# Pairing the second expert products on the tensor engine, with a deeper hidden ring and an in-place first layer norm

A Trainium2 kernel in raw Bass, reviewed for correctness before it was run.

## The reference

~~~python
import numpy as np
import jax
import jax.numpy as jnp
def _softmax(x, axis=-1):
    return jax.nn.softmax(x, axis=axis)
def _gelu(x):
    return jax.nn.gelu(x, approximate=True)
def _silu(x):
    return jax.nn.silu(x)
def _sigmoid(x):
    return jax.nn.sigmoid(x)
def _layernorm(x, axis=-1, eps=1e-05):
    m = jnp.mean(x, axis=axis, keepdims=True)
    v = jnp.var(x, axis=axis, keepdims=True)
    return (x - m) / jnp.sqrt(v + eps)
def _scatter_add(tgt, idx, src, axis=0):
    return tgt.at[idx].add(src)
def _segment_sum(src, seg, n):
    return jax.ops.segment_sum(src, seg, n)
kernel_name = 'mk_metaformer_d1_conv_nchw256_r4_8d0fac'
def setup_inputs(seed: int=0):
    np.random.seed(seed)
    _w = jnp.asarray
    def _rec_inputs():
        import jax
        import jax.numpy as jnp
        _gk = jax.random.key(seed)
        x = -0.0002928 + 1 * jax.random.normal(jax.random.fold_in(_gk, 1), (4, 64, 16, 16), jnp.float32)
        return x
    x = _rec_inputs()
    def _L0_conv_setup():
        import jax, jax.numpy as jnp
        import numpy as np
        K_SIZE = 3
        STRIDE = 1
        DIL = 1
        PAD = (K_SIZE - 1) // 2 * DIL
        OFF_PAD = (K_SIZE - 1) // 2
        KK = K_SIZE * K_SIZE
        def _bilinear_sample(x, ys, xs):
            B, C, H, W = x.shape
            _, K, Ho, Wo = ys.shape
            y0 = jnp.floor(ys)
            x0 = jnp.floor(xs)
            y1, x1 = (y0 + 1.0, x0 + 1.0)
            wy1 = ys - y0
            wy0 = 1.0 - wy1
            wx1 = xs - x0
            wx0 = 1.0 - wx1
            x_flat = x.reshape(B, C, H * W)
            def gather_term(yi, xi, wt):
                valid = (yi >= 0) & (yi < H) & (xi >= 0) & (xi < W)
                yc = jnp.clip(yi, 0, H - 1).astype(jnp.int32)
                xc = jnp.clip(xi, 0, W - 1).astype(jnp.int32)
                idx = (yc * W + xc).reshape(B, -1)
                g = jax.vmap(lambda xf, i: xf[:, i])(x_flat, idx)
                w = (wt * valid.astype(wt.dtype)).reshape(B, 1, -1)
                return g * w
            out = gather_term(y0, x0, wy0 * wx0) + gather_term(y0, x1, wy0 * wx1) + gather_term(y1, x0, wy1 * wx0) + gather_term(y1, x1, wy1 * wx1)
            return out.reshape(B, C, K, Ho, Wo)
        def _dcn_v2(x, w_off, b_off, w_dcn):
            B, C, H, W = x.shape
            om = jax.lax.conv_general_dilated(x, w_off, (STRIDE, STRIDE), [(OFF_PAD, OFF_PAD)] * 2, dimension_numbers=('NCHW', 'OIHW', 'NCHW')) + b_off[None, :, None, None]
            offset = om[:, :2 * KK]
            mask = jax.nn.sigmoid(om[:, 2 * KK:])
            Ho, Wo = (offset.shape[2], offset.shape[3])
            off = offset.reshape(B, KK, 2, Ho, Wo)
            off_y, off_x = (off[:, :, 0], off[:, :, 1])
            kh = (jnp.arange(KK) // K_SIZE).astype(jnp.float32)
            kw = (jnp.arange(KK) % K_SIZE).astype(jnp.float32)
            py = (jnp.arange(Ho) * STRIDE - PAD).astype(jnp.float32)
            px = (jnp.arange(Wo) * STRIDE - PAD).astype(jnp.float32)
            ys = py[None, None, :, None] + (kh * DIL)[None, :, None, None] + off_y
            xs = px[None, None, None, :] + (kw * DIL)[None, :, None, None] + off_x
            sampled = _bilinear_sample(x, ys, xs)
            sampled = sampled * mask[:, None]
            w = w_dcn.reshape(w_dcn.shape[0], C, KK)
            return jnp.einsum('bckhw,ock->bohw', sampled, w)
        key = jax.random.key(seed)
        k1, k2, k3, k4 = jax.random.split(key, 4)
        B, C, H, W = (4, 64, 16, 16)
        O = 64
        x = jax.random.normal(k1, (B, C, H, W), jnp.float32)
        w_off = jax.random.normal(k2, (3 * KK, C, K_SIZE, K_SIZE), jnp.float32) * 0.01
        b_off = jax.random.normal(k3, (3 * KK,), jnp.float32) * 0.01
        w_dcn = jax.random.normal(k4, (O, C, K_SIZE, K_SIZE), jnp.float32) * (1.0 / np.sqrt(C * KK))
        return {'x': x, 'w_off': w_off, 'b_off': b_off, 'w_dcn': w_dcn}
    _L0_conv_all = _L0_conv_setup()
    _L0_conv_in = {k: v for k, v in _L0_conv_all.items() if k in ('w_off', 'b_off', 'w_dcn')}
    del _L0_conv_all
    def _L0_ffn_setup():
        import jax, jax.numpy as jnp
        import numpy as np
        TOP_K = 2
        key = jax.random.key(seed)
        ks = jax.random.split(key, 4)
        B, L, D, H, E = (8, 1024, 64, 256, 8)
        s = 0.02
        return {'x': jax.random.normal(ks[0], (B, L, D), jnp.float32), 'Wg': jax.random.normal(ks[1], (D, E), jnp.float32) * s, 'bg': jnp.zeros((E,), jnp.float32), 'W1': jax.random.normal(ks[2], (E, D, H), jnp.float32) * s, 'b1': jnp.zeros((E, H), jnp.float32), 'W2': jax.random.normal(ks[3], (E, H, D), jnp.float32) * s, 'b2': jnp.zeros((E, D), jnp.float32)}
    _L0_ffn_all = _L0_ffn_setup()
    _L0_ffn_in = {k: v for k, v in _L0_ffn_all.items() if k in ('Wg', 'bg', 'W1', 'b1', 'W2', 'b2')}
    del _L0_ffn_all
    return {'x': x, 'L0_conv_w_off': _L0_conv_in['w_off'], 'L0_conv_b_off': _L0_conv_in['b_off'], 'L0_conv_w_dcn': _L0_conv_in['w_dcn'], 'L0_ffn_Wg': _L0_ffn_in['Wg'], 'L0_ffn_bg': _L0_ffn_in['bg'], 'L0_ffn_W1': _L0_ffn_in['W1'], 'L0_ffn_b1': _L0_ffn_in['b1'], 'L0_ffn_W2': _L0_ffn_in['W2'], 'L0_ffn_b2': _L0_ffn_in['b2']}
def reference(x, L0_conv_w_off, L0_conv_b_off, L0_conv_w_dcn, L0_ffn_Wg, L0_ffn_bg, L0_ffn_W1, L0_ffn_b1, L0_ffn_W2, L0_ffn_b2):
    import jax
    import jax.numpy as jnp
    def _L0_conv_ref(x, w_off, b_off, w_dcn):
        import jax, jax.numpy as jnp
        import numpy as np
        K_SIZE = 3
        STRIDE = 1
        DIL = 1
        PAD = (K_SIZE - 1) // 2 * DIL
        OFF_PAD = (K_SIZE - 1) // 2
        KK = K_SIZE * K_SIZE
        def _bilinear_sample(x, ys, xs):
            B, C, H, W = x.shape
            _, K, Ho, Wo = ys.shape
            y0 = jnp.floor(ys)
            x0 = jnp.floor(xs)
            y1, x1 = (y0 + 1.0, x0 + 1.0)
            wy1 = ys - y0
            wy0 = 1.0 - wy1
            wx1 = xs - x0
            wx0 = 1.0 - wx1
            x_flat = x.reshape(B, C, H * W)
            def gather_term(yi, xi, wt):
                valid = (yi >= 0) & (yi < H) & (xi >= 0) & (xi < W)
                yc = jnp.clip(yi, 0, H - 1).astype(jnp.int32)
                xc = jnp.clip(xi, 0, W - 1).astype(jnp.int32)
                idx = (yc * W + xc).reshape(B, -1)
                g = jax.vmap(lambda xf, i: xf[:, i])(x_flat, idx)
                w = (wt * valid.astype(wt.dtype)).reshape(B, 1, -1)
                return g * w
            out = gather_term(y0, x0, wy0 * wx0) + gather_term(y0, x1, wy0 * wx1) + gather_term(y1, x0, wy1 * wx0) + gather_term(y1, x1, wy1 * wx1)
            return out.reshape(B, C, K, Ho, Wo)
        def _dcn_v2(x, w_off, b_off, w_dcn):
            B, C, H, W = x.shape
            om = jax.lax.conv_general_dilated(x, w_off, (STRIDE, STRIDE), [(OFF_PAD, OFF_PAD)] * 2, dimension_numbers=('NCHW', 'OIHW', 'NCHW')) + b_off[None, :, None, None]
            offset = om[:, :2 * KK]
            mask = jax.nn.sigmoid(om[:, 2 * KK:])
            Ho, Wo = (offset.shape[2], offset.shape[3])
            off = offset.reshape(B, KK, 2, Ho, Wo)
            off_y, off_x = (off[:, :, 0], off[:, :, 1])
            kh = (jnp.arange(KK) // K_SIZE).astype(jnp.float32)
            kw = (jnp.arange(KK) % K_SIZE).astype(jnp.float32)
            py = (jnp.arange(Ho) * STRIDE - PAD).astype(jnp.float32)
            px = (jnp.arange(Wo) * STRIDE - PAD).astype(jnp.float32)
            ys = py[None, None, :, None] + (kh * DIL)[None, :, None, None] + off_y
            xs = px[None, None, None, :] + (kw * DIL)[None, :, None, None] + off_x
            sampled = _bilinear_sample(x, ys, xs)
            sampled = sampled * mask[:, None]
            w = w_dcn.reshape(w_dcn.shape[0], C, KK)
            return jnp.einsum('bckhw,ock->bohw', sampled, w)
        return _dcn_v2(x, w_off, b_off, w_dcn)
    def _L0_ffn_ref(x, Wg, bg, W1, b1, W2, b2):
        import jax, jax.numpy as jnp
        import numpy as np
        TOP_K = 2
        B, L, D = x.shape
        E = W1.shape[0]
        xf = x.reshape(-1, D)
        gate_logits = xf @ Wg + bg
        top_w, top_i = jax.lax.top_k(gate_logits, TOP_K)
        top_w = jax.nn.softmax(top_w, axis=-1)
        w_dense = jnp.sum(jax.nn.one_hot(top_i, E, dtype=xf.dtype) * top_w[..., None], axis=1)
        out = jnp.zeros_like(xf)
        for e in range(E):
            h = jax.nn.gelu(xf @ W1[e] + b1[e], approximate=False)
            out = out + w_dense[:, e:e + 1] * (h @ W2[e] + b2[e])
        return out.reshape(B, L, D)
    def _gn(v, G=32, eps=1e-05):
        B_, C_, H_, W_ = v.shape
        g = v.reshape(B_, G, C_ // G, H_, W_)
        m = jnp.mean(g, axis=(2, 3, 4), keepdims=True)
        s = jnp.var(g, axis=(2, 3, 4), keepdims=True)
        return ((g - m) / jnp.sqrt(s + eps)).reshape(v.shape)
    def _ln_c(v, eps=1e-06):
        m = jnp.mean(v, axis=1, keepdims=True)
        s = jnp.var(v, axis=1, keepdims=True)
        return (v - m) / jnp.sqrt(s + eps)
    def _ln_t(v, eps=1e-05):
        m = jnp.mean(v, axis=-1, keepdims=True)
        s = jnp.var(v, axis=-1, keepdims=True)
        return (v - m) / jnp.sqrt(s + eps)
    def _to_tokens(v):
        B_, C_, H_, W_ = v.shape
        return v.reshape(B_, C_, H_ * W_).transpose(0, 2, 1)
    def _from_tokens(t, like):
        B_, C_, H_, W_ = like.shape
        return t.transpose(0, 2, 1).reshape(B_, C_, H_, W_)
    x = x + _L0_conv_ref(_ln_c(x), L0_conv_w_off, L0_conv_b_off, L0_conv_w_dcn)
    t = _to_tokens(x)
    t = t + _L0_ffn_ref(_ln_t(t), L0_ffn_Wg, L0_ffn_bg, L0_ffn_W1, L0_ffn_b1, L0_ffn_W2, L0_ffn_b2)
    x = _from_tokens(t, x)
    return x
_drawn_inputs = setup_inputs
def setup_inputs(seed=0):
    import zlib
    import numpy as np
    out = dict(_drawn_inputs(seed))
    spreads = {'L0_ffn_bg': (0.0, 0.1), 'L0_ffn_b1': (0.0, 0.711), 'L0_ffn_b2': (0.0, 0.1)}
    factors = {'L0_conv_b_off': 8.0, 'L0_ffn_W1': 3.224, 'L0_ffn_W2': 2.67}
    for name, (base, spread) in spreads.items():
        noise = np.random.default_rng([zlib.crc32(name.encode()), seed]).standard_normal(out[name].shape)
        drawn = base * np.exp(spread * noise) if base else spread * noise
        out[name] = jnp.asarray(drawn.astype(out[name].dtype))
    for name, factor in factors.items():
        out[name] = (out[name] * factor).astype(out[name].dtype)
    return out
~~~

## The kernel before

This version passed the check below.

Parts that the change does not touch are left out, as marked.

~~~python
from contextlib import ExitStack
import concourse.bass as bass
from concourse import mybir
F32 = mybir.dt.float32
F32R = mybir.dt.float32r
I32 = mybir.dt.int32
U32 = mybir.dt.uint32
ACT = mybir.ActivationFunctionType
ALU = mybir.AluOpType
P = 128
NB, C, H, W = 4, 64, 16, 16
HW = H * W
NT = HW // P
KS = 3
TAPS = KS * KS
OM = 3 * TAPS
O = 64
E, HID = 8, 256
HC = HID // P
PAIRS = E // 2
ST = HW // P
RPT = P // W
HP, WP = H + 2, W + 2
GROUP = 3
UNITS = TAPS // GROUP
SLOTS = NB * TAPS
TAP_BEATS = 4
BEATS = TAP_BEATS * TAPS
W1_CHUNKS = 2
V_PIECES = [(st, lo, n) for st in range(ST) for lo, n in ((0, 5), (5, 4))]
LN_C_EPS, LN_T_EPS = 1e-6, 1e-5
AT_RING, A_RING, H_RING = 4, 6, 3
T_WIDE = 12
LAG = 1
WARM = 10
WARM_TAPS = 8
PE_AT = dict(tap=0, sample=8, conv=(-27, -32, -31, -32), om=(-23, -28, -27, -28), value=(-15, -21, -17, -17),
             t1=(43, 47, 47, 51), stack=(54, 54, 54, 58), gate=(58, 59, 58, 62), logits=(60, 66, 60, 64),
             weights=(70, 71, 70, 76), spread0=(74, 74, 74, 81), spread1=(77, 78, 81, 83), xn=(-31, -33, -34, -33),
             fold=(110, 110, 114, 97))
ACT_AT = dict(hi=0, hats=(-11, -20, -20, -20), conv=(-26, -30, -30, -31), value=(-17, -23, -17, -19),
              half=(37, 39, 40, 40), stack=(54, 54, 54, 58), gate=(58, 56, 56, 61), tanh=(64, 66, 64, 70),
              weights=(69, 70, 70, 75), spread0=(73, 74, 74, 79), spread1=(77, 79, 78, 83), pad=(-42, -34, -35, -34))
DVE_AT = dict(lo=4, positions=(-18, -24, -24, -24), value=(-13, -19, -14, -15),
              product=(0, 0, 0, -12, -13, -14, -12, -13, -14, -12, -13, -14, -6, -7, -8, -6, -7, -8, -12, -13, -14,
                  -7, -14, -15, -13, -8, -9, -9, -3, -10, -7, -8, -9, -7, -8, -13), residual=(41, 41, 40, 41),
              stats=(46, 44, 44, 48), norm=(48, 51, 51, 55), top=(60, 64, 64, 68), gates=(64, 66, 66, 70),
              xn=(-34, -36, -39, -36), fin=(111, 111, 111, 98), spread0=(75, 75, 75, 79), spread1=(79, 79, 79, 83))
POOL_AT = dict(dist=(-19, -28, -28, -28), haty=(-12, -19, -19, -15), product=(3, 5, 3, 3, 3, 3, 3, 3, 3, 3, 3, -1),
               rstd=(42, 41, 40, 45))
SETUP_AT = dict(w1_hi0=11, w1_hi1=29, w1_lo0=40, w1_lo1=41, sel=31, v0_0=3, v0_1=6, v0_2=1, v0_3=1)
VALUE_STEP = 6
FFN_AT = [[67, 74, 77, 83, 88, 93, 97, 105],
# ... lines 54 to 56 left out
POOL_TILES = [(1,), (0, 1), (1,), (0, 1), (0, 1), (1,), (0, 1), (0, 1), (0, 1), (0, 1), (0, 1), (0, 1)]
W1_POOL = [True, False]
LAST_BEAT = BEATS * (NB - 1) + FFN_AT[-1][-1]
def due(beat, offset, first=0):
    offsets = (offset,) * NB if isinstance(offset, int) else offset
    return [b for b in range(first, NB) if BEATS * b + offsets[b] == beat]
# ... lines 63 to 67 left out
def pieces_due(beat, offset):
    offsets = (offset,) * NB if isinstance(offset, int) else offset
    return [(b, piece) for b in range(1, NB) for piece in range(len(V_PIECES))
            if BEATS * b + offsets[b] + VALUE_STEP * piece == beat]
def units_due(beat, offset):
    offsets = (offset,) * NB * UNITS if isinstance(offset, int) else offset
    return [u for u in range(1, NB * UNITS) if TAP_BEATS * GROUP * (u - 1) + offsets[u] == beat]
def products_due(beat, offset):
    offsets = (offset,) * SLOTS if isinstance(offset, int) else offset
    return [slot for slot in range(GROUP, SLOTS) if TAP_BEATS * slot + offsets[slot] == beat]
def on_pool(u, j):
    return j in POOL_TILES[u]
def made(slot, pool):
    if slot < GROUP:
        return slot + 1
    if pool:
        return GROUP + sum(on_pool(u, j) for u in range(1, slot // GROUP + 1) for j in range(NT))
    return GROUP + sum(not on_pool(t // GROUP, j) for t in range(GROUP, slot + 1) for j in range(NT))
def first_products(beat):
    return [(b, e) for b in range(NB) for e in range(E) if BEATS * b + FFN_AT[b][e] == beat]
def second_products(beat):
    def through(s):
        first = sum(BEATS * b + FFN_AT[b][e] <= s for b in range(NB) for e in range(E))
        return first if s == LAST_BEAT else max(0, first - LAG)
    return [divmod(n, E) for n in range(through(beat - 1), through(beat))]
def metaformer_kernel(nc, x_tok, x_ch, w_off, b_off, w_dcn, wg, bg, w1, b1, w2, b2, out):
    ctx = ExitStack()
    with ctx:
        def sb(name, shape, dt=F32):
            return ctx.enter_context(nc.sbuf_tensor(name, shape, dt))
        def ps(name):
            return ctx.enter_context(nc.psum_tensor(name, [P, 512], F32))
        def sem(name):
            return ctx.enter_context(nc.semaphore(name))
        xt = sb("xt", [P, NB * NT, C])
        xc = sb("xc", [C, NB, HW])
        woff_raw = sb("woff_raw", [P, TAPS, OM])
        wdcn_raw = sb("wdcn_raw", [P, TAPS, O])
        w1_raw = sb("w1_raw", [P, E // 2, HID])
        w1_half_hi = sb("w1_half_hi", [P, E // 2, HID], F32R)
# ... lines 108 to 110 left out
        bg_bc = sb("bg_bc", [P, E])
        b1_col = sb("b1_col", [P, E * HC])
        b2_col = sb("b2_col", [P, PAIRS])
        w2_sb = sb("w2_sb", [P, E, HC, O])
        woff = sb("woff", [P, TAPS, 2 * OM], F32R)
        wdcn_hi = sb("wdcn_hi", [P, TAPS, O], F32R)
# ... lines 117 to 121 left out
        fold = sb("fold", [P, O])
        sel_f = sb("sel_f", [2 * E, PAIRS, 2, O])
        sel = sb("sel", [2 * E, PAIRS, 2 * O], F32R)
        grid = sb("grid", [P, W])
        eight = sb("eight", [P, E])
        power = sb("power", [P, NB * NT])
        pidx = sb("pidx", [P, 1], I32)
        prow_i = sb("prow_i", [P, 1], I32)
        pcol_i = sb("pcol_i", [P, 1], I32)
        prow = sb("prow", [P, 1])
        pcol = sb("pcol", [P, 1])
        tapyx = sb("tapyx", [P, 2 * TAPS])
        base = sb("base", [P, NT, OM])
        st1 = sb("st1", [P, NB * NT, 6])
        mv1 = sb("mv1", [P, NB * NT, 2])
        ve1 = sb("ve1", [P, NB * NT])
        rs1 = sb("rs1", [P, NB * NT])
        xn1 = sb("xn1", [P, NB * NT, C])
        xn1_hl = sb("xn1_hl", [P, NB * NT, 2 * C], F32R)
        xpad = sb("xpad", [P, NB, HP, WP], F32R)
        xflat = sb("xflat", [P, NB, HW], F32R)
        om_sb = sb("om_sb", [2 * OM, 2, HW])
        pos_a = sb("pos_a", [P, NT, OM])
        pos = sb("pos", [P, 2, NT, OM])
        tanh_m = sb("tanh_m", [P, 2, NT, TAPS])
        mask = sb("mask", [P, 2, NT, TAPS])
        dist = sb("dist", [P, NT, 2 * TAPS, W])
        adist = sb("adist", [P, NT, 2 * TAPS, W])
        hats = sb("hats", [P, 2, NT, 2 * TAPS, W])
        haty = sb("haty", [P, 2, NT, TAPS, W])
        at = sb("at", [P, AT_RING, NT, GROUP, HW])
        a_hi = sb("a_hi", [P, A_RING, ST, HW], F32R)
        a_lo = sb("a_lo", [P, A_RING, ST, HW], F32R)
        v_hl = sb("v_hl", [P, NB, ST, TAPS, 2 * O], F32R)
        c1 = sb("c1", [O, 2, HW])
# ... lines 157 to 190 left out
        Y_BANKS = [[bank_y] * PAIRS] * (NB - 2) + [[bank_y, bank_p] * 2, [bank_y, bank_p, *bank_t]]
# ... lines 192 to 218 left out
        CONSTS = 8
        block = ctx.enter_context(nc.Block())
        @block.sync
        def _(sp):
            sp.dma_start(xt[:, 0:NT, :], x_tok[:, 0:NT, :]).then_inc(ld_xt0, 16)
            sp.dma_start(xt[:, NT:, :], x_tok[:, NT:, :]).then_inc(ld_xt1, 16)
            sp.dma_start(boff_bc[:, :], b_off.partition_broadcast(P)).then_inc(ld_boff, 16)
            for half in range(2):
                sp.dma_start(wdcn_raw[half * C:(half + 1) * C, :, :], w_dcn).then_inc(ld_wdcn, 16)
            for half in range(2):
                sp.dma_start(wg_raw[half * C:(half + 1) * C, :], wg).then_inc(ld_wg, 16)
            sp.dma_start(w1_raw[:, :, :], w1).then_inc(ld_w1, 16)
            sp.dma_start(xc[:, :, :], x_ch).then_inc(ld_xc, 16)
            sp.dma_start(bg_bc[:, :], bg.partition_broadcast(P)).then_inc(ld_bias, 16)
            sp.dma_start(b1_col[:, :], b1).then_inc(ld_bias, 16)
            sp.dma_start(b2_col[:, :], b2).then_inc(ld_bias, 16)
            sp.dma_start(w2_sb[:, :, :, :], w2).then_inc(ld_w2, 16)
            for dst, part, ready in ((w1_hi, w1_half_hi, w1_hi_ready), (w1_lo, w1_half_lo, w1_lo_ready)):
                sp.wait_ge(ready, W1_CHUNKS)
                for half in range(2):
                    for rows in range(2):
                        sp.dma_start(dst[rows * C:(rows + 1) * C, half * E // 2:(half + 1) * E // 2, :].bitcast(F32),
                                     part[half * C:(half + 1) * C, :, :].bitcast(F32)).then_inc(w1_copied, 16)
            for b in range(NB):
                sp.wait_ge(fin_ready, b + 1)
# ... lines 244 to 246 left out
        def _(pool):
# ... lines 248 to 266 left out
            for i, row in enumerate((0, -E)):
                pool.wait_ge(pool_chain, i + 1)
                pool.affine_select(out=sel_f[:, :, :, :], in_=sel_f[:, :, :, :], compare_op=ALU.not_equal, fill=1.0,
                                   base=row, pattern=[[-2, PAIRS], [-1, 2], [0, O]], channel_multiplier=1).then_inc(pool_chain, 1)
            pool.wait_ge(wdcn_hi_ready, 1)
            pool.tensor_tensor(wdcn_lo[:, :, :], wdcn_raw[:, :, :], wdcn_hi[:, :, :].bitcast(F32), ALU.subtract).then_inc(wdcn_ready, 1)
            rstd(var1, ve1[:, NT:], rs1[:, NT:], 2, rstd1)
            def product(u, taps=(0, GROUP)):
# ... lines 275 to 281 left out
                if u >= AT_RING:
                    pool.wait_ge(tap_T, GROUP * (u - AT_RING + 1))
                k0, k1 = (g * GROUP + k for k in taps)
                shape = [P, k1 - k0, H, W]
# ... lines 286 to 297 left out
            pool.tensor_tensor(haty[:, 0, 1, :, :], hats[:, 0, 1, 0:TAPS, :],
                               mask[:, 0, 1, :].unsqueeze(2).broadcast_to([P, TAPS, H]), ALU.mult).then_inc(hats0_ready[1], 1)
            for k in range(GROUP):
                product(0, (k, k + 1))
# ... lines 302 to 310 left out
            def masked_hats(b):
                pool.wait_ge(tanh_done, b + 1)
                pool.tensor_scalar(mask[:, b % 2, :, :], tanh_m[:, b % 2, :, :], 0.5, 0.5, ALU.mult, ALU.add).then_inc(mask_ready, 1)
                pool.wait_ge(mask_ready, b + 1)
                pool.wait_ge(hats_ready, b + 1)
                pool.tensor_tensor(haty[:, b % 2, :, :, :], hats[:, b % 2, :, 0:TAPS, :],
                                   mask[:, b % 2, :, :].unsqueeze(3).broadcast_to([P, NT, TAPS, H]), ALU.mult).then_inc(haty_ready, 1)
            for beat in range(LAST_BEAT + 1):
                for b in due(beat, POOL_AT["haty"], 1):
                    masked_hats(b)
                for b in due(beat, POOL_AT["dist"], 1):
                    distances(b)
                for u in units_due(beat, POOL_AT["product"]):
                    product(u)
                for i in setup_due(beat, "w1_lo"):
                    if W1_POOL[i]:
                        pool.wait_ge(w1_hi_ready, i + 1)
                        es = slice(i * E // 2 // W1_CHUNKS, (i + 1) * E // 2 // W1_CHUNKS)
                        pool.tensor_tensor(w1_half_lo[:, es, :], w1_raw[:, es, :], w1_half_hi[:, es, :].bitcast(F32), ALU.subtract).then_inc(w1_lo_ready, 1)
                for b in due(beat, POOL_AT["rstd"]):
                    rstd(var2, ve2[:, b % 2, :], rs2[:, b % 2, :], b + 1, rstd2)
                for b, e in second_products(beat):
                    j = e // 2
                    if e % 2 == 1 and 0 < j < PAIRS - (b == NB - 1):
                        pool.wait_ge(tmp_ready, PAIRS * b + j + 1)
                        if j > 1:
                            pool.wait_ge(ya_ready, (PAIRS - 1) * b + j - 1)
                        elif b > 0:
                            pool.wait_ge(fold_done, b)
                        prev = tmp[:, 0, :] if j == 1 else ya[:, j - 2, :]
                        pool.tensor_tensor(ya[:, j - 1, :], prev, tmp[:, j, :], ALU.add).then_inc(ya_ready, 1)
        @block.scalar
        def _(act):
            for half in range(2):
                act.dma_start(woff_raw[half * C:(half + 1) * C, :, :], w_off).then_inc(ld_woff, 16)
            act.wait_ge(pool_const, 3)
            act.activation(tanh_d[:, 0:1], power[:, 0:1], ACT.Gelu).then_inc(act_chain, 1)
            chain = [1]
            def chained(ins):
                chain[0] += 1
                ins.then_inc(act_chain, 1)
                act.wait_ge(act_chain, chain[0])
            def pad_image(b, bank, col):
                act.wait_ge(xn1T, b + 1)
                act.wait_ge(pool_const, CONSTS)
                act.activation(xpad[:, b, 1:1 + H, 1:1 + W],
                               bank[:, col:col + HW].rearrange("p (y x) -> p y x", x=W), ACT.Copy).then_inc(xpad_ready, 1)
                act.activation(xflat[:, b, :], bank[:, col:col + HW], ACT.Copy).then_inc(xflat_ready, 1)
            def save_offsets(b):
                act.wait_ge(om_done, b + 1)
                bank = bank_h[0] if b == 0 else bank_p
                act.activation(om_sb[:, b % 2, :], bank[0:2 * OM, 0:HW], ACT.Copy).then_inc(om_saved, 1)
            def hat_steps(b):
                act.wait_ge(pos_ready, b + 1)
# ... lines 365 to 367 left out
                chained(act.activation(adist[:, first:, :, :], dist[:, first:, :, :], ACT.Abs))
                act.activation(hats[:, b % 2, first:, :, :], adist[:, first:, :, :], ACT.Relu, bias=1.0, scale=-1.0).then_inc(hats_ready, 1)
            def value_hi(b, piece):
                st, k0, n = V_PIECES[piece]
                bank = V0_BANKS[piece] if b == 0 else bank_p
                act.wait_ge(v_done, len(V_PIECES) * b + piece + 1)
                act.activation(v_hl[:, b, st, k0:k0 + n, 0:O], bank[:, 0:n * O].rearrange("p (k o) -> p k o", o=O),
                               ACT.Copy).then_inc(v_hi, 1)
# ... lines 376 to 382 left out
            for beat in range(LAST_BEAT + 1):
                for slot in taps_due(beat, ACT_AT["hi"]):
                    act.wait_ge(tap_T, slot + 1)
                    if slot >= A_RING:
                        act.wait_ge(tap_mm, slot - A_RING + 1)
                    act.activation(a_hi[:, slot % A_RING, :, :].rearrange("p s t -> p (s t)"), t_bank(slot)[:, :],
                                   ACT.Copy).then_inc(tap_hi, 1)
# ... lines 390 to 420 left out
                for b in due(beat, ACT_AT["weights"]):
                    act.wait_ge(wdT, b + 1)
                    act.activation(wt[:, :], bank_c[0:2 * E, 0:HW], ACT.Copy).then_inc(wt_ready, 1)
                for half in range(2):
                    for b in due(beat, ACT_AT[f"spread{half}"]):
                        if b == NB - 1:
                            continue
                        act.wait_ge(spread_done, 2 * b + half + 1)
                        if b >= 2:
                            act.wait_ge(tmp_ready, PAIRS * (b - 1))
                        act.activation(spread[:, b % 2, 2 * half:2 * half + 2, :].rearrange("p j t -> p (j t)"),
                                       bank_c[:, :], ACT.Copy).then_inc(spread_ready, 1)
                for b, e in first_products(beat):
                    n = E * b + e
                    act.wait_ge(h_done, n + 1)
                    if n == 0:
                        act.wait_ge(ld_bias, 48)
                    if n >= H_RING:
                        act.wait_ge(y_done, n - H_RING + 1)
                    for c in range(HC):
                        act.activation(hid[:, n % H_RING, c, :], h_bank(n)[:, c * HW:(c + 1) * HW], ACT.Gelu,
                                       bias=b1_col[:, e * HC + c:e * HC + c + 1]).then_inc(h_ready, 1)
        @block.vector
        def _(dve):
            chain = [0]
            def chained(ins):
                chain[0] += 1
                ins.then_inc(dve_chain, 1)
                dve.wait_ge(dve_chain, chain[0])
            def norm_stats(tiles, ready):
                for t in tiles:
                    last = dve.bn_stats(st1[:, t, :], xt[:, t, :])
                chained(last)
                for t in tiles:
                    last = dve.bn_aggr(mv1[:, t, :], st1[:, t, :])
                chained(last)
                a, z = tiles[0], tiles[-1] + 1
                dve.tensor_scalar(ve1[:, a:z], mv1[:, a:z, 1], LN_C_EPS, None, ALU.add).then_inc(ready, 1)
            def norm_apply(tiles, n):
                dve.wait_ge(rstd1, n)
                for t in tiles:
                    last = dve.tensor_scalar(xn1[:, t, :], xt[:, t, :], mv1[:, t, 0:1], rs1[:, t:t + 1], ALU.subtract, ALU.mult)
                chained(last)
            def norm_split(tiles):
# ... lines 465 to 481 left out
            def add_bias():
                dve.wait_ge(ld_boff, 16)
                dve.tensor_tensor(base[:, :, :], base[:, :, :], boff_bc[:, :].unsqueeze(1).broadcast_to([P, NT, OM]),
                                  ALU.add).then_inc(base_ready, 1)
            def positions(b):
                dve.wait_ge(omT, b + 1)
                chained(dve.tensor_tensor(pos_a[:, :, :], bank_p[:, 0:NT * 2 * OM].rearrange("p (j m) -> p j m", j=NT)[:, :, 0:OM],
                                          base[:, :, :], ALU.add))
                dve.tensor_tensor(pos[:, b % 2, :, :], bank_p[:, 0:NT * 2 * OM].rearrange("p (j m) -> p j m", j=NT)[:, :, OM:],
                                  pos_a[:, :, :], ALU.add).then_inc(pos_ready, 1)
            def hats_0():
                d, a = dist[:, 0, :, :], adist[:, 0, :, :]
# ... lines 494 to 497 left out
                dve.wait_ge(tanh_done, 1)
                dve.tensor_scalar(mask[:, 0, :, :], tanh_m[:, 0, :, :], 0.5, 0.5, ALU.mult, ALU.add).then_inc(mask_ready, 1)
                dve.wait_ge(mask_ready, 1)
                dve.tensor_tensor(haty[:, 0, 0, :, :], hats[:, 0, 0, 0:TAPS, :],
                                  mask[:, 0, 0, :].unsqueeze(2).broadcast_to([P, TAPS, H]), ALU.mult).then_inc(hats0_ready[0], 1)
            def product(slot):
                u = slot // GROUP
# ... lines 505 to 511 left out
                if u >= AT_RING:
                    dve.wait_ge(tap_T, GROUP * (u - AT_RING + 1))
                for j in range(NT):
                    if not on_pool(u, j):
                        dve.tensor_tensor(
                            at[:, u % AT_RING, j, slot % GROUP, :].rearrange("p (y x) -> p y x", x=W),
                            haty[:, b % 2, j, k, :].unsqueeze(2).broadcast_to([P, H, W]),
                            hats[:, b % 2, j, TAPS + k, :].unsqueeze(1).broadcast_to([P, H, W]), ALU.mult).then_inc(at_dve, 1)
            def value_lo(b, piece):
                st, k0, n = V_PIECES[piece]
                bank = V0_BANKS[piece] if b == 0 else bank_p
                dve.wait_ge(v_hi, len(V_PIECES) * b + piece + 1)
                dve.tensor_tensor(v_hl[:, b, st, k0:k0 + n, O:], bank[:, 0:n * O].rearrange("p (k o) -> p k o", o=O),
                                  v_hl[:, b, st, k0:k0 + n, 0:O].bitcast(F32), ALU.subtract).then_inc(v_lo, 1)
# ... lines 526 to 549 left out
            def finish(b):
                dve.wait_ge(fold_done, b + 1)
                dve.tensor_tensor(fin[:, b, :], bank_c[0:O, 0:HW], t1[:, b, :], ALU.add).then_inc(fin_ready, 1)
            for beat in range(LAST_BEAT + 1):
                for b in due(beat, DVE_AT["xn"], 1):
# ... lines 555 to 562 left out
                for slot in taps_due(beat, DVE_AT["lo"]):
                    dve.wait_ge(tap_hi, slot + 1)
                    dve.tensor_tensor(a_lo[:, slot % A_RING, :, :].rearrange("p s t -> p (s t)"), t_bank(slot)[:, :],
                                      a_hi[:, slot % A_RING, :, :].bitcast(F32).rearrange("p s t -> p (s t)"),
                                      ALU.subtract).then_inc(tap_lo, 1)
                for i in setup_due(beat, "w1_lo"):
                    if not W1_POOL[i]:
# ... lines 570 to 574 left out
                for b in due(beat, DVE_AT["residual"]):
# ... lines 576 to 578 left out
                    chained(dve.tensor_tensor(c2[:, b % 2, :], c1[:, b % 2, :], xc[:, b, :], ALU.add))
                    dve.tensor_tensor(t1[:, b, :], bank_o[0:O, 0:HW], c2[:, b % 2, :], ALU.add).then_inc(t1_ready, 1)
                for b in due(beat, DVE_AT["stats"]):
                    dve.wait_ge(t1T, b + 1)
# ... lines 583 to 587 left out
                    chained(last)
                    dve.tensor_scalar(ve2[:, b % 2, :], mv2[:, b % 2, :, 1], LN_T_EPS, None, ALU.add).then_inc(var2, 1)
                for b in due(beat, DVE_AT["norm"]):
                    dve.wait_ge(rstd2, b + 1)
# ... lines 592 to 598 left out
                for b in due(beat, DVE_AT["top"]):
# ... lines 600 to 603 left out
                    chained(dve.tensor_tensor(lg_a[:, :, :], lg[:, :, 0:E],
                                              bg_bc[:, :].unsqueeze(1).broadcast_to([P, NT, E]), ALU.add))
                    dve.tensor_tensor(logit[:, :, :], lg[:, :, E:], lg_a[:, :, :], ALU.add).then_inc(logit_ready, 1)
                    dve.wait_ge(logit_ready, b + 1)
                    for j in range(NT):
# ... lines 609 to 617 left out
                    dve.tensor_tensor(onehot[:, :, :, :], eight[:, :].unsqueeze(1).unsqueeze(1).broadcast_to([P, NT, 2, E]),
                                      topf[:, :, :].unsqueeze(3).broadcast_to([P, NT, 2, E]), ALU.is_equal)
                for b in due(beat, DVE_AT["gates"]):
                    dve.wait_ge(tanh_d_done, b + 1)
                    dve.tensor_scalar(pw[:, :, 0], tanh_d[:, :], 0.5, 0.5, ALU.mult, ALU.add)
                    chained(dve.tensor_scalar(pw[:, :, 1], tanh_d[:, :], -0.5, 0.5, ALU.mult, ALU.add))
                    chained(dve.tensor_tensor(gated[:, :, :, :], onehot[:, :, :, :],
                                              pw[:, :, :].unsqueeze(3).broadcast_to([P, NT, 2, E]), ALU.mult))
                    chained(dve.tensor_tensor(wd[:, :, :], gated[:, :, 0, :], gated[:, :, 1, :], ALU.add))
                    split(wd_hl[:, :, 0:E], wd_hl[:, :, E:], wd[:, :, :], wd_ready)
                for half in range(2):
                    for b in due(beat, DVE_AT[f"spread{half}"], NB - 1):
                        dve.wait_ge(spread_done, 2 * b + half + 1)
                        dve.tensor_copy(spread[:, b % 2, 2 * half:2 * half + 2, :].rearrange("p j t -> p (j t)"),
                                        bank_c[:, :]).then_inc(spread_ready, 1)
                for b, e in second_products(beat):
                    if e % 2 == 1:
                        j = e // 2
                        dve.wait_ge(y_done, E * b + e + 1)
                        dve.wait_ge(spread_ready, 2 * b + j // 2 + 1)
                        if b > 0:
                            dve.wait_ge(ya_ready, (PAIRS - 1) * (b - 1) + max(j, 1))
                        dve.scalar_tensor_tensor(tmp[:, j, :], Y_BANKS[b][j][:, 0:HW], b2_col[:, j:j + 1], spread[:, b % 2, j, :],
                                                 ALU.add, ALU.mult).then_inc(tmp_ready, 1)
                for b in due(beat, DVE_AT["fin"]):
                    if b < NB - 1:
                        finish(b)
            finish(NB - 1)
        @block.tensor
        def _(pe):
            released = {}
            def take(name, sem_, value):
                if name in released:
                    pe.wait_ge(*released[name])
                released[name] = (sem_, value)
            def transpose_xn(b, bank, col):
                pe.wait_ge(xn1_ready, b + 1)
                for j in range(NT):
                    last = pe.transpose(bank[:, col + j * P:col + (j + 1) * P], xn1_hl[:, NT * b + j, :].bitcast(F32), ident[:, :])
                last.then_inc(xn1T, 1)
            def conv(b):
                bank = bank_h[0] if b == 0 else bank_p
                if b > 0:
                    take("p", om_saved, b + 1)
                pe.wait_ge(xpad_ready, b + 1)
                for k in range(TAPS):
# ... lines 664 to 673 left out
            def value(b, piece):
# ... lines 675 to 685 left out
                pe.matmul(bank[:, 0:n * O], src, wdcn_hi[:, k0:k0 + n, :], start=True, stop=False)
                pe.matmul(bank[:, 0:n * O], src, wdcn_lo[:, k0:k0 + n, :], start=False, stop=True).then_inc(v_done, 1)
            def keep_warm(n, bank):
                for _ in range(n):
                    pe.matmul(bank[:, 0:P], ident[:, :], ident[:, :], start=True, stop=True)
# ... lines 691 to 701 left out
            def sample(slot):
                b, k = divmod(slot, TAPS)
                pe.wait_ge(tap_lo, slot + 1)
                if k == 0:
                    pe.wait_ge(v_lo, len(V_PIECES) * (b + 1))
                    if b > 0:
                        pe.wait_ge(t1_ready, b)
                for st in range(ST):
                    for part in (a_hi, a_lo):
                        last = pe.matmul(bank_o[:, 0:HW], v_hl[:, b, st, k, :], part[:, slot % A_RING, st, :],
                                         start=(k == 0 and st == 0 and part is a_hi),
                                         stop=(k == TAPS - 1 and st == ST - 1 and part is a_lo))
                last.then_inc(tap_mm, 1)
            def hidden(b, e):
                n = E * b + e
                if n == 0:
                    pe.wait_ge(tap_lo, T_WIDE)
                    pe.wait_ge(w1_copied, 16 * 8)
                if e == 0:
                    pe.wait_ge(x2s_ready, b + 1)
                last_expert = max((m for m in range(n) if h_bank(m) is h_bank(n)), default=None)
                if last_expert is not None:
                    pe.wait_ge(h_ready, HC * (last_expert + 1))
                for c in range(HC):
                    dst = h_bank(n)[:, c * HW:(c + 1) * HW]
                    pe.matmul(dst, w1_hi[:, e, c * P:(c + 1) * P], x2s[:, b % 2, :], start=True, stop=False)
                    last = pe.matmul(dst, w1_lo[:, e, c * P:(c + 1) * P], x2s[:, b % 2, :], start=False, stop=True)
                last.then_inc(h_done, 1)
            def expert_out(n):
                b, e = divmod(n, E)
                j = e // 2
                if n == 0:
                    pe.wait_ge(ld_w2, 16)
                if e % 2 == 0:
                    bank = Y_BANKS[b][j]
                    if bank is bank_y or bank is bank_p:
                        take("y" if bank is bank_y else "p", tmp_ready, PAIRS * b + j + 1)
                    else:
                        pe.wait_ge(tap_lo, SLOTS)
                half = O * (e % 2)
                for c in range(HC):
                    pe.wait_ge(h_ready, HC * n + c + 1)
                    last = pe.matmul(Y_BANKS[b][j][half:half + O, 0:HW], w2_sb[:, e, c, :], hid[:, n % H_RING, c, :],
                                     start=(c == 0), stop=(c == HC - 1))
                last.then_inc(y_done, 1)
            def fold_experts(b):
                take("c", fin_ready, b + 1)
                pe.wait_ge(fold_ready, 1)
                last_b = b == NB - 1
                pe.wait_ge(ya_ready, (PAIRS - 1) * (b + 1) - last_b)
                last = pe.matmul(bank_c[0:O, 0:HW], fold[:, :], ya[:, PAIRS - 2 - last_b, :], start=True, stop=not last_b)
                if last_b:
                    pe.wait_ge(tmp_ready, PAIRS * NB)
                    last = pe.matmul(bank_c[0:O, 0:HW], fold[:, :], tmp[:, PAIRS - 1, :], start=False, stop=True)
                last.then_inc(fold_done, 1)
            pending = []
            for beat in range(LAST_BEAT + 1):
                for slot in taps_due(beat, PE_AT["tap"]):
                    pe.wait_ge(at_dve, made(slot, False))
                    pe.wait_ge(at_pool, made(slot, True))
                    last_tap = max((t for t in range(slot) if t_bank(t) is t_bank(slot)), default=None)
                    if last_tap is not None:
                        pe.wait_ge(tap_lo, last_tap + 1)
                    if slot == 3:
                        pe.wait_ge(v_lo, len(V_PIECES))
                    for st in range(ST):
                        for j in range(NT):
                            last = pe.transpose(t_bank(slot)[:, st * HW + j * P:st * HW + (j + 1) * P],
                                                at[:, slot // GROUP % AT_RING, j, slot % GROUP, st * P:(st + 1) * P], ident[:, :])
                    last.then_inc(tap_T, 1)
                for slot in taps_due(beat, PE_AT["sample"]):
                    sample(slot)
                for b in due(beat, PE_AT["xn"], 1):
                    take("p", xflat_ready, b + 1)
                    transpose_xn(b, bank_p, 0)
                for b in due(beat, PE_AT["conv"], 1):
                    conv(b)
# ... lines 779 to 800 left out
                for b in due(beat, PE_AT["logits"]):
                    pe.wait_ge(lg_saved, b + 1)
                    take("c", logit_ready, b + 1)
                    for j in range(NT):
                        last = pe.transpose(bank_c[:, j * 2 * E:(j + 1) * 2 * E], lg_sb[:, j * P:(j + 1) * P], ident[0:2 * E, 0:2 * E])
                    last.then_inc(lgT, 1)
                for b in due(beat, PE_AT["weights"]):
                    take("c", wt_ready, b + 1)
                    pe.wait_ge(wd_ready, b + 1)
                    for j in range(NT):
                        last = pe.transpose(bank_c[0:2 * E, j * P:(j + 1) * P], wd_hl[:, j, :].bitcast(F32), ident[:, :])
                    last.then_inc(wdT, 1)
                for half in range(2):
                    for b in due(beat, PE_AT[f"spread{half}"]):
                        take("c", spread_ready, 2 * b + half + 1)
                        pe.wait_ge(wt_ready, b + 1)
                        pe.wait_ge(sel_ready, 1)
                        for j in range(2):
                            last = pe.matmul(bank_c[:, j * HW:(j + 1) * HW], sel[:, 2 * half + j, :], wt[:, :], start=True, stop=True)
                        last.then_inc(spread_done, 1)
                for b, e in first_products(beat):
                    hidden(b, e)
                    pending.append(E * b + e)
                    if len(pending) > LAG:
                        expert_out(pending.pop(0))
                for b in due(beat, PE_AT["fold"]):
                    if b < NB - 1:
                        fold_experts(b)
            while pending:
                expert_out(pending.pop(0))
            fold_experts(NB - 1)
def kernel(**inputs):
    import numpy as np
    import concourse.bacc as bacc
    from concourse.bass_utils import run_bass_kernel_spmd
    x = np.asarray(inputs["x"])
    w_off = np.asarray(inputs["L0_conv_w_off"])
    b_off = np.asarray(inputs["L0_conv_b_off"])
    order = np.concatenate([np.arange(TAPS) * 2, np.arange(TAPS) * 2 + 1, np.arange(2 * TAPS, 3 * TAPS)])
    arrays = {
        "x_tok": x.reshape(NB, C, NT, P).transpose(3, 0, 2, 1).reshape(P, NB * NT, C),
        "x_ch": x.reshape(NB, C, HW).transpose(1, 0, 2),
        "w_off": w_off[order].reshape(OM, C, TAPS).transpose(1, 2, 0),
        "b_off": b_off[order],
        "w_dcn": np.asarray(inputs["L0_conv_w_dcn"]).reshape(O, C, TAPS).transpose(1, 2, 0),
        "wg": np.asarray(inputs["L0_ffn_Wg"]),
        "bg": np.asarray(inputs["L0_ffn_bg"]),
        "w1": np.asarray(inputs["L0_ffn_W1"]).reshape(2, E // 2, C, HID).transpose(0, 2, 1, 3).reshape(P, E // 2, HID),
        "b1": np.asarray(inputs["L0_ffn_b1"]).reshape(E * HC, P).T,
        "w2": np.asarray(inputs["L0_ffn_W2"]).reshape(E, HC, P, O).transpose(2, 0, 1, 3),
        "b2": np.asarray(inputs["L0_ffn_b2"]).reshape(PAIRS, 2 * O).T,
    }
    arrays = {f"in_{n}": np.ascontiguousarray(a) for n, a in arrays.items()}
    nc = bacc.Bacc("TRN2", target_bir_lowering=False, num_devices=1)
    args = [nc.dram_tensor(n, a.shape, mybir.dt.from_np(a.dtype), kind="ExternalInput").ap() for n, a in arrays.items()]
    out = nc.dram_tensor("out_0", (NB, C, HW), F32, kind="ExternalOutput").ap()
# ... lines 857 to 860 left out
~~~

## The change

The second FFN products are issued per pair of experts instead of per expert. For each hidden chunk, the two experts of a pair run back to back into the lower and upper 64 partitions of one PSUM bank, so that two column tiles of the array can overlap. `y_done` then counts pairs, and the hidden ring grows from three to four slots so that a whole pair can be held while the next experts pass through Gelu. The 2 KiB per partition this costs is recovered by normalising the token image in place, with `xn1` becoming another name for `xt`.

~~~diff
--- before.py
+++ after.py
@@ -28,9 +28,9 @@
 BEATS = TAP_BEATS * TAPS
 W1_CHUNKS = 2
 V_PIECES = [(st, lo, n) for st in range(ST) for lo, n in ((0, 5), (5, 4))]
 LN_C_EPS, LN_T_EPS = 1e-6, 1e-5
-AT_RING, A_RING, H_RING = 4, 6, 3
+AT_RING, A_RING, H_RING = 4, 6, 4
 T_WIDE = 12
 LAG = 1
 WARM = 10
 WARM_TAPS = 8
@@ -87,10 +87,10 @@
     return [(b, e) for b in range(NB) for e in range(E) if BEATS * b + FFN_AT[b][e] == beat]
 def second_products(beat):
     def through(s):
         first = sum(BEATS * b + FFN_AT[b][e] <= s for b in range(NB) for e in range(E))
-        return first if s == LAST_BEAT else max(0, first - LAG)
-    return [divmod(n, E) for n in range(through(beat - 1), through(beat))]
+        return (first if s == LAST_BEAT else max(0, first - LAG)) // 2
+    return [divmod(n, PAIRS) for n in range(through(beat - 1), through(beat))]
 def metaformer_kernel(nc, x_tok, x_ch, w_off, b_off, w_dcn, wg, bg, w1, b1, w2, b2, out):
     ctx = ExitStack()
     with ctx:
         def sb(name, shape, dt=F32):
@@ -135,9 +135,9 @@
         st1 = sb("st1", [P, NB * NT, 6])
         mv1 = sb("mv1", [P, NB * NT, 2])
         ve1 = sb("ve1", [P, NB * NT])
         rs1 = sb("rs1", [P, NB * NT])
-        xn1 = sb("xn1", [P, NB * NT, C])
+        xn1 = xt
         xn1_hl = sb("xn1_hl", [P, NB * NT, 2 * C], F32R)
         xpad = sb("xpad", [P, NB, HP, WP], F32R)
         xflat = sb("xflat", [P, NB, HW], F32R)
         om_sb = sb("om_sb", [2 * OM, 2, HW])
@@ -328,11 +328,10 @@
                         es = slice(i * E // 2 // W1_CHUNKS, (i + 1) * E // 2 // W1_CHUNKS)
                         pool.tensor_tensor(w1_half_lo[:, es, :], w1_raw[:, es, :], w1_half_hi[:, es, :].bitcast(F32), ALU.subtract).then_inc(w1_lo_ready, 1)
                 for b in due(beat, POOL_AT["rstd"]):
                     rstd(var2, ve2[:, b % 2, :], rs2[:, b % 2, :], b + 1, rstd2)
-                for b, e in second_products(beat):
-                    j = e // 2
-                    if e % 2 == 1 and 0 < j < PAIRS - (b == NB - 1):
+                for b, j in second_products(beat):
+                    if 0 < j < PAIRS - (b == NB - 1):
                         pool.wait_ge(tmp_ready, PAIRS * b + j + 1)
                         if j > 1:
                             pool.wait_ge(ya_ready, (PAIRS - 1) * b + j - 1)
                         elif b > 0:
@@ -435,9 +434,9 @@
                     act.wait_ge(h_done, n + 1)
                     if n == 0:
                         act.wait_ge(ld_bias, 48)
                     if n >= H_RING:
-                        act.wait_ge(y_done, n - H_RING + 1)
+                        act.wait_ge(y_done, (n - H_RING) // 2 + 1)
                     for c in range(HC):
                         act.activation(hid[:, n % H_RING, c, :], h_bank(n)[:, c * HW:(c + 1) * HW], ACT.Gelu,
                                        bias=b1_col[:, e * HC + c:e * HC + c + 1]).then_inc(h_ready, 1)
         @block.vector
@@ -629,17 +628,15 @@
                     for b in due(beat, DVE_AT[f"spread{half}"], NB - 1):
                         dve.wait_ge(spread_done, 2 * b + half + 1)
                         dve.tensor_copy(spread[:, b % 2, 2 * half:2 * half + 2, :].rearrange("p j t -> p (j t)"),
                                         bank_c[:, :]).then_inc(spread_ready, 1)
-                for b, e in second_products(beat):
-                    if e % 2 == 1:
-                        j = e // 2
-                        dve.wait_ge(y_done, E * b + e + 1)
-                        dve.wait_ge(spread_ready, 2 * b + j // 2 + 1)
-                        if b > 0:
-                            dve.wait_ge(ya_ready, (PAIRS - 1) * (b - 1) + max(j, 1))
-                        dve.scalar_tensor_tensor(tmp[:, j, :], Y_BANKS[b][j][:, 0:HW], b2_col[:, j:j + 1], spread[:, b % 2, j, :],
-                                                 ALU.add, ALU.mult).then_inc(tmp_ready, 1)
+                for b, j in second_products(beat):
+                    dve.wait_ge(y_done, PAIRS * b + j + 1)
+                    dve.wait_ge(spread_ready, 2 * b + j // 2 + 1)
+                    if b > 0:
+                        dve.wait_ge(ya_ready, (PAIRS - 1) * (b - 1) + max(j, 1))
+                    dve.scalar_tensor_tensor(tmp[:, j, :], Y_BANKS[b][j][:, 0:HW], b2_col[:, j:j + 1], spread[:, b % 2, j, :],
+                                             ALU.add, ALU.mult).then_inc(tmp_ready, 1)
                 for b in due(beat, DVE_AT["fin"]):
                     if b < NB - 1:
                         finish(b)
             finish(NB - 1)
@@ -726,24 +723,23 @@
                     dst = h_bank(n)[:, c * HW:(c + 1) * HW]
                     pe.matmul(dst, w1_hi[:, e, c * P:(c + 1) * P], x2s[:, b % 2, :], start=True, stop=False)
                     last = pe.matmul(dst, w1_lo[:, e, c * P:(c + 1) * P], x2s[:, b % 2, :], start=False, stop=True)
                 last.then_inc(h_done, 1)
-            def expert_out(n):
-                b, e = divmod(n, E)
-                j = e // 2
+            def experts_out(n):
+                b, j = divmod(n, PAIRS)
                 if n == 0:
                     pe.wait_ge(ld_w2, 16)
-                if e % 2 == 0:
-                    bank = Y_BANKS[b][j]
-                    if bank is bank_y or bank is bank_p:
-                        take("y" if bank is bank_y else "p", tmp_ready, PAIRS * b + j + 1)
-                    else:
-                        pe.wait_ge(tap_lo, SLOTS)
-                half = O * (e % 2)
+                bank = Y_BANKS[b][j]
+                if bank is bank_y or bank is bank_p:
+                    take("y" if bank is bank_y else "p", tmp_ready, PAIRS * b + j + 1)
+                else:
+                    pe.wait_ge(tap_lo, SLOTS)
+                pe.wait_ge(h_ready, HC * 2 * (n + 1))
                 for c in range(HC):
-                    pe.wait_ge(h_ready, HC * n + c + 1)
-                    last = pe.matmul(Y_BANKS[b][j][half:half + O, 0:HW], w2_sb[:, e, c, :], hid[:, n % H_RING, c, :],
-                                     start=(c == 0), stop=(c == HC - 1))
+                    for half in range(2):
+                        e = 2 * j + half
+                        last = pe.matmul(bank[O * half:O * half + O, 0:HW], w2_sb[:, e, c, :], hid[:, (E * b + e) % H_RING, c, :],
+                                         start=(c == 0), stop=(c == HC - 1))
                 last.then_inc(y_done, 1)
             def fold_experts(b):
                 take("c", fin_ready, b + 1)
                 pe.wait_ge(fold_ready, 1)
@@ -753,9 +749,8 @@
                 if last_b:
                     pe.wait_ge(tmp_ready, PAIRS * NB)
                     last = pe.matmul(bank_c[0:O, 0:HW], fold[:, :], tmp[:, PAIRS - 1, :], start=False, stop=True)
                 last.then_inc(fold_done, 1)
-            pending = []
             for beat in range(LAST_BEAT + 1):
                 for slot in taps_due(beat, PE_AT["tap"]):
                     pe.wait_ge(at_dve, made(slot, False))
                     pe.wait_ge(at_pool, made(slot, True))
@@ -819,16 +814,15 @@
                             last = pe.matmul(bank_c[:, j * HW:(j + 1) * HW], sel[:, 2 * half + j, :], wt[:, :], start=True, stop=True)
                         last.then_inc(spread_done, 1)
                 for b, e in first_products(beat):
                     hidden(b, e)
-                    pending.append(E * b + e)
-                    if len(pending) > LAG:
-                        expert_out(pending.pop(0))
+                    issued = E * b + e + 1
+                    if issued > LAG and (issued - LAG) % 2 == 0:
+                        experts_out((issued - LAG) // 2 - 1)
                 for b in due(beat, PE_AT["fold"]):
                     if b < NB - 1:
                         fold_experts(b)
-            while pending:
-                expert_out(pending.pop(0))
+            experts_out(PAIRS * NB - 1)
             fold_experts(NB - 1)
 def kernel(**inputs):
     import numpy as np
     import concourse.bacc as bacc
~~~

## The check

The check is the build for the chip, then a run in the instruction-level simulator with its race detector on. The run must end, and the outputs must be finite and agree with the reference within bounds. The ways it can end:

A. it passes
B. a data race: two accesses to the same memory (SBUF, PSUM or DRAM) that nothing orders, a PSUM bank conflict among them
C. a semaphore race: a wait that different increments can meet, or an increment or clear that is not ordered with a wait and can change what the wait sees
D. deadlock or hang: instructions wait on each other for ever, whether the build finds the cycle, the simulator stops, or the run times out
E. NaN or inf turns up in an output or on the way
F. wrong values: finite, but they differ from the reference by more than the check allows
G. a read of memory that was never written or still holds another tile's data, or an access out of bounds
H. the build refuses the kernel: no space, an operand or instruction that the hardware rules do not allow, or a check of the builder such as low-precision accumulation
I. the chip stops the program with an error

## The review, before the run

**PSUM accumulation, the least trusted place.** `experts_out` opens two groups in one bank. The order is half 0 with `start`, half 1 with `start`, then the two closing matmuls for c = 1.

If a start cleared written-bits over all partitions of the bank, half 0's c = 1 product would overwrite its c = 0 product. The Trainium skill's PSUM page says the clear covers the bank times the 32-partition quadrants written, and that groups in different quadrants are independent. Half 0 is partitions 0–63 (quadrants 0 and 1) and half 1 is 64–127 (quadrants 2 and 3), so no bit is shared. Both matmuls use all 128 rows, so only the column tile differs. The old code never had both groups open, so its pass does not prove this point.

**One increment per pair.** `last.then_inc(y_done, 1)` sits on half 1's c = 1 matmul. Half 0 finishes earlier because matmuls complete in program order; `hidden` and `sample` already rely on this.

**Pair counts.** `experts_out` runs when `issued` is 3, 5, …, 31, which gives pairs 0 to 14. The call after the loop gives pair 15, so `y_done` ends at 16. DVE waits for `PAIRS * b + j + 1`, from 1 to 16. `second_products` yields pair m once `(first - 1) // 2` reaches m + 1, at the beat of hidden 2m + 2. The old odd expert 2m + 1 came at that same beat, so the DVE and Pool order is unchanged. `LAST_BEAT` yields the final pair.

**Hidden ring.** Gelu n writes slot n % 4, last read for expert n − 4, which lies in pair (n − 4)//2. The wait `(n - H_RING) // 2 + 1` is exactly that pair: n = 4 and 5 need 1, n = 6 needs 2, n = 31 needs 14. On the read side, `h_ready >= HC * 2 * (n + 1)` is 4 per pair and covers both chunks of both experts.

**Deadlock.** `experts_out(m)` follows hidden 2m + 2 and needs Gelus through 2m + 1. Gelu 2m + 1 needs only `y_done >= m - 1`. Of the Gelus, hidden 2m + 2 waits only for those of an earlier expert on its own bank; the first expert of a batch also waits for `x2s_ready`. Gelu n waits for a pair issued after hidden n − 2 or n − 3, no later than in the old code. Relative to other PE work, only the even expert's product moved, and only later. Fold still follows the last pair of its batch, which sits where the old odd expert did.

**Output banks.** `take` waits for `tmp_ready` of the previous pair on y or p and records `PAIRS * b + j + 1`, as before. By the visible offsets, the conv-side uses of `bank_p` for batch 3 end near beat 110, before batch 2's FFN alternates y and p. The last two pairs use `bank_t` behind `tap_lo >= SLOTS`.

**In-place norm.** Shapes and dtype match: `[P, NB * NT, C]` fp32. `bn_stats` reads `xt`, and `chained(last)` completes before `norm_apply` can overwrite it. `norm_apply` is elementwise with identical input and output addresses, and `chained` orders it before the split. The residual reads `xc`, not `xt`. The second load writes tiles `NT:`, disjoint from the first two. Some DVE lines are not shown; a late read of raw `xt` there would break values, but no visible step needs one.

**Space.** A `hid` slot is HC × HW × 4 = 2048 bytes per partition. The removed `xn1` was 8 × 64 × 4 = 2048 bytes, so the total is unchanged if `hid` is fp32 and sized by `H_RING`.

**Lost implicit ordering.** ACT's wait `h_done >= n + 1` already implies the earlier products on the in-order PE, so the looser `y_done` wait removes no protection. DVE's pair wait reaches the same PE position as before.

**Numerics.** Each output sums the same two products in the same order, with the same bias and gate.

Chances: A 88%, B 3%, C 1%, D 2%, E 1%, F 3%, G 0.5%, H 1%, I 0.5%.

Forecast: A.

## The result

The version passed the check. It also gave the right result on a Trainium2 chip.

## An earlier try

An earlier version of this change was refused by the build:

~~~text
AssertionError: ran out of SBUF while allocating tensor ya (dt.float32[128, 3, 256]); need 3072B, have 2528B (base=226816, top=229344)
  line 851, in kernel: metaformer_kernel(nc, *args, out)
  line 183, in metaformer_kernel: ya = sb("ya", [P, 3, HW])
  line 97, in sb: return ctx.enter_context(nc.sbuf_tensor(name, shape, dt))
~~~

From that version to this one:

~~~diff
--- before.py
+++ after.py
@@ -23,19 +23,19 @@
 HP, WP = H + 2, W + 2
 GROUP = 3
 UNITS = TAPS // GROUP
 SLOTS = NB * TAPS
 TAP_BEATS = 4
 BEATS = TAP_BEATS * TAPS
 W1_CHUNKS = 2
 V_PIECES = [(st, lo, n) for st in range(ST) for lo, n in ((0, 5), (5, 4))]
 LN_C_EPS, LN_T_EPS = 1e-6, 1e-5
-AT_RING, A_RING, H_RING = 4, 6, 6
+AT_RING, A_RING, H_RING = 4, 6, 4
 T_WIDE = 12
 LAG = 1
 WARM = 10
 WARM_TAPS = 8
 PE_AT = dict(tap=0, sample=8, conv=(-27, -32, -31, -32), om=(-23, -28, -27, -28), value=(-15, -21, -17, -17),
              t1=(43, 47, 47, 51), stack=(54, 54, 54, 58), gate=(58, 59, 58, 62), logits=(60, 66, 60, 64),
              weights=(70, 71, 70, 76), spread0=(74, 74, 74, 81), spread1=(77, 78, 81, 83), xn=(-31, -33, -34, -33),
              fold=(110, 110, 114, 97))
 ACT_AT = dict(hi=0, hats=(-11, -20, -20, -20), conv=(-26, -30, -30, -31), value=(-17, -23, -17, -19),
@@ -130,19 +130,19 @@
         pcol_i = sb("pcol_i", [P, 1], I32)
         prow = sb("prow", [P, 1])
         pcol = sb("pcol", [P, 1])
         tapyx = sb("tapyx", [P, 2 * TAPS])
         base = sb("base", [P, NT, OM])
         st1 = sb("st1", [P, NB * NT, 6])
         mv1 = sb("mv1", [P, NB * NT, 2])
         ve1 = sb("ve1", [P, NB * NT])
         rs1 = sb("rs1", [P, NB * NT])
-        xn1 = sb("xn1", [P, NB * NT, C])
+        xn1 = xt
         xn1_hl = sb("xn1_hl", [P, NB * NT, 2 * C], F32R)
         xpad = sb("xpad", [P, NB, HP, WP], F32R)
         xflat = sb("xflat", [P, NB, HW], F32R)
         om_sb = sb("om_sb", [2 * OM, 2, HW])
         pos_a = sb("pos_a", [P, NT, OM])
         pos = sb("pos", [P, 2, NT, OM])
         tanh_m = sb("tanh_m", [P, 2, NT, TAPS])
         mask = sb("mask", [P, 2, NT, TAPS])
         dist = sb("dist", [P, NT, 2 * TAPS, W])
~~~

## Which parts matter

Each of these was run through the same check:

- the change without its part at lines 332 to 439 (from `for b, e in second_products(beat):`) of the kernel before: deadlocked ("DeadlockException: Deadlock detected! / simulate(): machine quiescent with 23 timeline(s) still parked — deadlock: /   core 0 I-1712: parked on DeviceAcquire { device: Engine { engine: PE, component: WAIT_STAGE }, role: OTHER, parts: DeviceParts { mask: 65535, mode: 0 } }")
- the change without its part at lines 633 to 641 (from `for b, e in second_products(beat):`) of the kernel before: deadlocked ("DeadlockException: Deadlock detected! / simulate(): machine quiescent with 9 timeline(s) still parked — deadlock: /   core 0 I-1594: parked on SemWait { wait: SyncWait { sync_type: semaphore, id: 173, ant_name: Some("tmp_ready"), wait_mode: sem_ge_imm, wait_value: Some(1), wait_reg: None }, receive_overhead_ns: 12 }")

## Why

The change alters the unit of one semaphore and of one iterator. `y_done` now counts pairs, and `second_products` yields `(b, j)`. Every consumer has to move with them.

**Pool and ACT.** PE supplies 16 `y_done` increments: pairs 0 to 14 when `issued` is 3, 5, …, 31, and pair 15 after the loop. The last Gelu, n = 31, asks for `(n - H_RING) // 2 + 1` = 14. The run without the part at lines 332 to 439 kept the old forms and deadlocked.
- On ACT the old form asks n − 3. Gelu 7 would then wait for `y_done` 4, which pair 3 gives, and pair 3 first waits for `h_ready` 16, which Gelu 7's second chunk gives.
- On Pool the old body would take j as an expert number, so in each batch only j = 3 passes both `e % 2 == 1` and `0 < j` (j = 1 gives pair 0, which the second test drops). That is one `ya_ready` where batch 0's fold needs 3. Pool's next add waits for that fold through `fold_done`.

Either would hang. The part was left out whole and the printed message names a parked PE device, so the run does not say which bit first. In the passing version `ya_ready` gets 3 + 3 + 3 + 2 = 11, and the last fold asks for 11.

**DVE.** The run without the part at lines 633 to 641 is pinned more tightly. The old body skips j = 0. At j = 1 it waits for `y_done` 2 before writing its first `tmp`. On PE, pair 1 is on `bank_y` again, so `take` makes it wait for `tmp_ready` 1 before its matmuls, and those matmuls would give `y_done` 2. The tool shows a park on `tmp_ready` with value 1, which agrees.

**Two groups open in one bank.** Both halves issue `start=(c == 0)` before either closes. The output rows are `O * half:O * half + O`, that is 0–63 and 64–127. The Trainium skill's PSUM page states that a start clears the bank only over the 32-partition quadrants written. The halves share none, so half 1's start leaves half 0's partial sum alone. Two such groups on the same rows in different columns would lose the first partial sum (not run).

**Hidden ring.** On the read side, `pe.wait_ge(h_ready, HC * 2 * (n + 1))` covers both chunks of both experts. A count taken from the even expert only could let PE read an unfinished slot (not run). On the reuse side, Gelu n overwrites expert n − 4, in pair m = (n − 4)//2, which PE issues after hidden 2m + 2. That is at most hidden n − 2. ACT's `h_done` wait for n + 1 already stands behind that pair, so a slightly low `y_done` threshold would still be covered by PE order. One pair too high could still be met, since pair m + 1 needs Gelus through 2m + 3, which is at most n − 1. Two too high would hang, since pair m + 2 needs Gelu 2m + 5, which is n or n + 1 (neither run).

**In-place norm.** With `xn1 = xt`, `chained(last)` after `bn_stats` puts the raw reads before the overwrite. The overwrite is elementwise on its own addresses. Any later reader in the lines left out is covered only by the passing run.

**Space.** The earlier try had `H_RING` 6 and a separate `xn1`, and was 544 bytes short at `ya` (3072 needed, 2528 left). Two fewer slots of 2048 bytes, if `hid` is fp32, free 4096, and the alias frees 2048 more. Whether four slots alone would have fitted depends on tensors after `ya` that are left out, and it was not run. No timings are shown.

## On a chip

This version also gave the right result on a Trainium2 chip, so the simulator's written-bits model did not mislead here. The independence of groups in different quadrants of one bank rests on the measurement the Trainium skill's PSUM page reports. Whether the two column tiles really overlap and save time is shown by nothing here.

## The review in hindsight

The forecast was right. Two steps decided it. One placed the halves on quadrants 0–1 and 2–3, which closes the question of two open groups. The other counted `y_done` up to 16 and matched ACT's `(n - H_RING) // 2 + 1` to pairs, with values for n = 4, 5, 6 and 31. The deadlock paragraph set the PE and ACT waits in issue order, and the runs with a part left out hung on counts of this kind.

One spot is thin. For Pool the review only says that the "DVE and Pool order is unchanged". It does not count `ya_ready`, which comes to 11 against the fold's demand of 11. That chain is one of two places where the run with the old Pool and ACT part would hang.

The space paragraph made its balance depend on `hid` being fp32 and said so; that was fair.

## What to carry to other kernels

When a semaphore or a shared iterator changes its unit, list every wait and every loop on each engine that uses it and recount all of them: here leaving either consumer part in the old unit deadlocked. Work out the largest value asked for and compare it with the total supplied. Before two accumulation groups are open in one PSUM bank with a start each, check that the 32-partition quadrants their outputs touch are disjoint. When a ring grows, recount the bytes, since a build can be refused over a few hundred.
